# A change to a kernel

A Trainium2 kernel in raw Bass for eight cores. Each change is traced through the code before it is run; then its result is given, and at the end why.

## The inputs

From the reference program:

~~~python
kernel_name = 'mk_prb_d1_jaxref_1024_a08d0b'
def setup_inputs(seed: int = 0):
    np.random.seed(seed)
    _w = jnp.asarray
    def _L0_attn_setup():
        import jax, jax.numpy as jnp
        import numpy as np
        NUM_HEADS = 16
        PAD_ID = 0.0
        key = jax.random.key(seed)
        ks = jax.random.split(key, 9)
        B, T, C = (2, 2048, 1024)
        x = jax.random.normal(ks[0], (B, T, C), dtype=jnp.float32)
        lim = (6.0 / (C + C)) ** 0.5
        def w(k):
            return jax.random.uniform(k, (C, C), dtype=jnp.float32, minval=-lim, maxval=lim)
        def b(k):
            return jax.random.uniform(k, (C,), dtype=jnp.float32)
        return {'x': x, 'wq_w': w(ks[1]), 'wq_b': b(ks[2]), 'wk_w': w(ks[3]), 'wk_b': b(ks[4]), 'wv_w': w(ks[5]), 'wv_b': b(ks[6]), 'wo_w': w(ks[7]), 'wo_b': b(ks[8])}
    _L0_attn_in = _L0_attn_setup()
    def _L0_ffn_setup():
        import jax, jax.numpy as jnp
        import numpy as np
        B, S, D_MODEL, D_HIDDEN = (4, 2048, 1024, 4096)
        def act_quant(x):
            scale = 127.0 / jnp.clip(jnp.max(jnp.abs(x), axis=-1, keepdims=True), 1e-05)
            return jnp.clip(jnp.round(x * scale), -128, 127) / scale
        def weight_quant(w):
            scale = 1.0 / jnp.clip(jnp.mean(jnp.abs(w)), 1e-05)
            return jnp.clip(jnp.round(w * scale), -1, 1) / scale
        def bit_linear(x, w):
            xq = x + jax.lax.stop_gradient(act_quant(x) - x)
            wq = w + jax.lax.stop_gradient(weight_quant(w) - w)
            return jnp.einsum('bsd,hd->bsh', xq, wq)
        def depthwise_conv1d(x_bcl, w, b):
            y = jax.lax.conv_general_dilated(x_bcl, w, window_strides=(1,), padding=[(1, 1)], dimension_numbers=('NCH', 'OIH', 'NCH'), feature_group_count=x_bcl.shape[1])
            return y + b[None, :, None]
        key = jax.random.key(seed)
        ks = jax.random.split(key, 5)
        lim1 = 1.0 / np.sqrt(D_MODEL)
        lim2 = 1.0 / np.sqrt(D_HIDDEN)
        limc = 1.0 / np.sqrt(3.0)
        return {'x': jax.random.normal(ks[0], (B, S, D_MODEL), dtype=jnp.float32), 'w1': jax.random.uniform(ks[1], (D_HIDDEN, D_MODEL), jnp.float32, -lim1, lim1), 'conv_w': jax.random.uniform(ks[2], (D_HIDDEN, 1, 3), jnp.float32, -limc, limc), 'conv_b': jax.random.uniform(ks[3], (D_HIDDEN,), jnp.float32, -limc, limc), 'w2': jax.random.uniform(ks[4], (D_MODEL, D_HIDDEN), jnp.float32, -lim2, lim2)}
    _L0_ffn_in = _L0_ffn_setup()
    _d = {
        "L0_attn_x": _L0_attn_in["x"],
        "L0_attn_wq_w": _L0_attn_in["wq_w"],
        "L0_attn_wq_b": _L0_attn_in["wq_b"],
        "L0_attn_wk_w": _L0_attn_in["wk_w"],
        "L0_attn_wk_b": _L0_attn_in["wk_b"],
        "L0_attn_wv_w": _L0_attn_in["wv_w"],
        "L0_attn_wv_b": _L0_attn_in["wv_b"],
        "L0_attn_wo_w": _L0_attn_in["wo_w"],
        "L0_attn_wo_b": _L0_attn_in["wo_b"],
        "L0_ffn_w1": _L0_ffn_in["w1"],
        "L0_ffn_conv_w": _L0_ffn_in["conv_w"],
        "L0_ffn_conv_b": _L0_ffn_in["conv_b"],
        "L0_ffn_w2": _L0_ffn_in["w2"],
    }
    _x0 = _d["L0_attn_x"]
    _d["L0_attn_x"] = jax.random.normal(jax.random.fold_in(jax.random.key(seed), 1), (8, 2048, 1024), dtype=_x0.dtype)
    del _x0
    return _d
~~~

## The kernel

This version passes the check below. Parts that the changes do not touch are left out, as marked.

~~~python
import numpy as np
import ml_dtypes
from contextlib import ExitStack
import concourse.bass as bass
import concourse.mybir as mybir
from concourse.bass_utils import run_bass_kernel_spmd
from concourse.alu_op_type import AluOpType as OP
F32 = mybir.dt.float32
BF16 = mybir.dt.bfloat16
FP8 = mybir.dt.float8e4
I32 = mybir.dt.int32
RSEED = float(0x5F3759DF)
AF = mybir.ActivationFunctionType
AX = mybir.AxisListType.X
T, C, H, DH, DF = 2048, 1024, 16, 64, 4096
NT = T // 128
NCH = C // 128
NJC = DF // 128
NHP = H // 2
QB = 512
NQB = T // QB
TBS = 512
NTB = T // TBS
M32 = 12582912.0
M64 = 6755399441055744.0
EPS = 1e-5
# ... lines 27 to 29 left out
NP = 5
NB1 = 4
def _build():
    nc = bass.Bass("TRN2", target_bir_lowering=False)
    def din(name, shape, dt=F32):
        return nc.dram_tensor(name, list(shape), dt, kind="ExternalInput").ap()
# ... lines 36 to 45 left out
    out_d = nc.dram_tensor("out", [T, C], F32, kind="ExternalOutput").ap()
    w1q_d = nc.dram_tensor("w1q_stage", [NJC // 2, 128, 2048], FP8, kind="Internal").ap()
    w2q_d = nc.dram_tensor("w2q_stage", [NJC // 2, 128, 2048], FP8, kind="Internal").ap()
    res_d = nc.dram_tensor("res_stage", [T, C], F32, kind="Internal").ap()
    st = ExitStack()
    E = st.enter_context
    semn, cnt = {}, {}
    def sem(name):
        if name not in semn:
            semn[name] = E(nc.semaphore(name))
            cnt[name] = 0
        return semn[name]
    def inc(name, by=1):
        sem(name); cnt[name] += by
        return cnt[name]
    def val(name):
        sem(name); return cnt[name]
    identf = E(nc.sbuf_tensor("identf_s", [128, 128], F32))
    identb = E(nc.sbuf_tensor("identb_s", [128, 128], BF16))
    ones128 = E(nc.sbuf_tensor("ones128_s", [128, 128], F32))
    bqc = E(nc.sbuf_tensor("bqc", [128, 8], F32))
    bkc = E(nc.sbuf_tensor("bkc", [128, 8], F32))
    bvc = E(nc.sbuf_tensor("bvc", [128, 8], F32))
    cws = E(nc.sbuf_tensor("cws", [128, 96], F32))
    cwe = E(nc.sbuf_tensor("cwe_s", [128, 192], F32))
    cbc = E(nc.sbuf_tensor("cbc", [128, 32], F32))
    meff = E(nc.sbuf_tensor("meff", [128, 1], F32))
    meffneg = E(nc.sbuf_tensor("meffneg", [128, 1], F32))
    keep = E(nc.sbuf_tensor("keep", [128, 16], F32))
    negm = E(nc.sbuf_tensor("negm", [128, 16], F32))
    rstd = E(nc.sbuf_tensor("rstd", [128, 16], F32))
    nmr = E(nc.sbuf_tensor("nmr", [128, 16], F32))
    mvar = E(nc.sbuf_tensor("mvar", [128, 2 * 16], F32))
    mvv = mvar.ap().rearrange("p (t k) -> p t k", k=2)
    ln_w = E(nc.sbuf_tensor("ln_w", [128, 4 * 4], F32))
    shc = E(nc.sbuf_tensor("shc", [128, 16], F32))
    bst = E(nc.sbuf_tensor("bst", [128, 2 * 12], F32))
    wsum = E(nc.sbuf_tensor("wsum", [128, 2 * 32], F32))
    sw = E(nc.sbuf_tensor("sw", [128, 2], F32))
    mw = E(nc.sbuf_tensor("mw", [128, 2], F32))
    tiny = E(nc.sbuf_tensor("tiny", [128, 16], F32))
    mx4 = E(nc.sbuf_tensor("mx4", [128, 4], F32))
    rc4 = E(nc.sbuf_tensor("rc4", [128, 4], F32))
    rden = E(nc.sbuf_tensor("rden", [128, 8], F32))
    xqT = E(nc.sbuf_tensor("xqT", [128, NCH * 2048], BF16))
    xqTv = xqT.ap().rearrange("p (c t) -> p c t", c=NCH)
    att = ExitStack()
    A = att.enter_context
    xnT = A(nc.sbuf_tensor("xnT", [128, NCH * 2048], BF16))
    xnTv = xnT.ap().rearrange("p (c t) -> p c t", c=NCH)
    wv_sb = A(nc.sbuf_tensor("wv_sb", [128, 2 * 4096], BF16))
    wqk = A(nc.sbuf_tensor("wqk", [128, 4 * 1024], BF16))
    g_xh = nc.sbuf_tensor("xhead", [128, 8 * 1024], F32); xh = g_xh.__enter__()
    g_xh.__exit__(None, None, None)
    ctx = A(nc.sbuf_tensor("ctx", [128, NCH * 2048], BF16))
    ctxv = ctx.ap().rearrange("p (c t) -> p c t", c=NCH)
    strm = A(nc.sbuf_tensor("strm", [128, 4 * 1024], F32))
    g_z8 = nc.sbuf_tensor("z8", [128, 4 * 1024], FP8); z8 = g_z8.__enter__()
    g_z8.__exit__(None, None, None)
    qbuf = A(nc.sbuf_tensor("qbuf", [128, 2 * 1024], BF16))
    kT = A(nc.sbuf_tensor("kroll", [128, 2 * 2048], BF16))
    kTv = kT.ap().rearrange("p (s t) -> p s t", s=2)
    qz = A(nc.sbuf_tensor("qz", [128, 4 * 1024], BF16))
    v_sb = A(nc.sbuf_tensor("v_sb", [128, NT * H * 65], BF16))
    v_v = v_sb.ap().rearrange("p (t h d) -> p t h d", t=NT, h=H)
    probs = A(nc.sbuf_tensor("probs", [128, NP * 1024], BF16))
    cn = A(nc.sbuf_tensor("cn", [128, 2 * 512], BF16))
    cnv = cn.ap().rearrange("p (s q d) -> p s q d", s=2, q=4)
    psV = A(nc.psum_tensor("psV", [128, 1024], F32))
    psQ = A(nc.psum_tensor("psQ", [128, 1024], F32))
    psS = A(nc.psum_tensor("psS", [128, 2048], F32))
    blk = E(nc.Block())
    def on(engname, fn):
        getattr(blk, engname)(fn)
    def w_src(ch):
        if ch < W1CH:
            r, h = ch // 4, ch % 4
            return w1_d[r * 128:(r + 1) * 128, h * 1024:(h + 1) * 1024]
        return w2_d[(ch - W1CH) * 128:(ch - W1CH + 1) * 128, :]
    NW = W1CH + W2CH
    NIT = NHP * NQB
    NSTEP = NIT * NT
    HS = NT - 5
    jobs = []
    head_after = {i: [] for i in range(NT + 1)}
    for i in range(1, NT + 1):
        if i % 4 == 0:
            head_after[i].append(("k", 0, i // 4 - 1))
        if i == 4:
            head_after[i].append(("q", 0, 0))
        if i == 14:
            head_after[i].append(("q", 1, 0))
        head_after[i].append(("v", i - 1, 0))
        jobs += head_after[i]
    strm_items = []
    for n in range(NT):
        strm_items += [("w", ch) for ch in range(4 * n, 4 * n + 4)] + [("x", n)]
    strm_items.insert(strm_items.index(("x", NT - 1)), ("m", 0))
    strm_items += [("gap", 0)] + [("z", ch) for ch in range(NW)]
    part_us = {"w": [1.2], "x": [0.9, 1.2, 0.9, 1.8], "m": [0.3], "gap": [5.0],
               "z": [0.8, 0.8, 0.9]}
    evac_us = {"k": 0.75, "q": 1.55, "v": 0.6, "t": 0.75, "x": 0.65, "m": 1.0}
    norm_us = 1.5
    n_pieces = {"k": 8, "q": 8, "v": 8, "t": 1, "x": 1, "m": 1}
    last_piece = {k: n - 1 for k, n in n_pieces.items()}
    piece_cost = {"k": 1.0, "q": 1.0, "v": 0.55, "t": 0.3, "x": 0.3, "m": 0.5}
    evac_steps = {"k": 2, "q": 3, "v": 2, "t": 2, "x": 2, "m": 2}
    cap_full = [1.2, 2.4, 2.4, 0.6, 0.6] + [2.0] * 11
    cap_less = [1.0, 2.0, 2.0, 0.4, 0.4] + [1.2] * 11
    due = {}
    for it in range(NIT):
        hp, s0 = it // NQB, it * NT
# ... lines 158 to 163 left out
        for m, job in enumerate(big):
# ... lines 165 to 167 left out
    def place_jobs():
# ... lines 169 to 172 left out
        for step in range(HS, NSTEP):
            cap = cap_full if step < 25 * NT else cap_less
            credit = min(credit + cap[step % NT], 4.0)
            while credit > 0.3:
# ... lines 177 to 186 left out
                if nxt == n_pieces[cur[0]]:
                    ends.append(step)
                    kinds.append(cur[0])
                    cur = None
        assert cur is None and not wait_list, (cur, wait_list)
        return pieces
    step_pieces = place_jobs()
# ... lines 194 to 232 left out
    NJOB = len(jobs)
    J_QKV = max(n for n, j in enumerate(jobs) if j[0] in "kqv") + 1
    J_X = max(n for n, j in enumerate(jobs) if j[0] == "x") + 1
# ... lines 236 to 239 left out
    LNG = [(0, 2), (2, 4), (4, 8), (8, 12), (12, 16)]
    def slot(j):
        n = jidx[j] % 2
        return psQ[:, n * 512:(n + 1) * 512]
    loads = [e for e in strm_items if e[0] in "wxz"]
    lidx = {e: n for n, e in enumerate(loads)}
    def strm_slot(e):
        b = lidx[e] % 4
        return strm[:, b * 1024:(b + 1) * 1024]
# ... lines 249 to 276 left out
                z_store(loads[n - 4][1])
        for ch in range(NW - 4, NW):
            z_store(ch)
    on("sync", a_sync)
    WQST = 16 * (NW // 4)
    def a_gload(g):
        g.memset(qz[:], 0.0).then_inc(sem("qz0"), 1)
        g.wait_ge(sem("x_l1"), 16)
        g.dma_start(out=wv_sb[:, 0:2048], in_=wv_d[0]).then_inc(sem("wv_l0"), 16)
        gv = [0]
        def dep(instr):
            instr.then_inc(sem("gv"), 1)
            gv[0] += 1
            g.wait_ge(sem("gv"), gv[0])
        def rsqrt(p):
            i0, i1 = LNG[p]
            cols = slice(i0, i1)
            ve, y, a, b = (ln_w[:, 4 * k:4 * k + i1 - i0] for k in range(4))
            g.wait_ge(sem("ln_v"), i1)
            dep(g.tensor_scalar(ve, mvv[:, cols, 1], EPS, None, OP.add))
            dep(g.tensor_scalar(y.bitcast(I32), ve.bitcast(I32), -0.5, RSEED, OP.mult, OP.add))
            for r in range(3):
                dep(g.tensor_tensor(a, y, y, OP.mult))
                dep(g.tensor_tensor(b, a, ve, OP.mult))
                dep(g.tensor_scalar(a, b, -0.5, 1.5, OP.mult, OP.add))
                if r < 2:
                    dep(g.tensor_tensor(y, y, a, OP.mult))
            dep(g.tensor_tensor(rstd[:, cols], y, a, OP.mult))
            dep(g.tensor_scalar(negm[:, cols], mvv[:, cols, 0], -1.0, None, OP.mult))
            g.tensor_tensor(nmr[:, cols], negm[:, cols], rstd[:, cols],
                            OP.mult).then_inc(sem("ln_s"), 1)
        for p in range(len(LNG)):
            rsqrt(p)
            if p == 1:
                g.dma_start(out=wqk[:, 1024:2048], in_=wk_d[0]).then_inc(sem("wk_l0"), 16)
                g.dma_start(out=wqk[:, 0:1024], in_=wq_d[0]).then_inc(sem("wq_l0"), 16)
            if p == 2:
                for dst, src in [(bvc[:], bv_d[:]), (cws[:], cw_d[:]), (cbc[:], cb_d[:]),
                                 (cwe[:], cwe_d[:]), (identf[:], idf_d[:]),
                                 (ones128[:], ones128_d[:])]:
                    g.dma_start(out=dst, in_=src).then_inc(sem("cst"), 16)
        g.wait_ge(sem("ln_x"), NT - 2)
        g.dma_start(out=wqk[:, 3072:4096], in_=wk_d[1]).then_inc(sem("wk_l1"), 16)
        g.dma_start(out=wqk[:, 2048:3072], in_=wq_d[1]).then_inc(sem("wq_l1"), 16)
        for n in range(1, 4):
            g.dma_start(out=wv_sb[:, n * 2048:(n + 1) * 2048], in_=wv_d[n]).then_inc(
                sem(f"wv_l{n}"), 16)
        for hp in range(2, NHP):
            o = (hp % 2) * 2048
            g.wait_ge(sem("pq_pe"), jidx[("k", hp - 2, 3)] + 1)
            g.wait_ge(sem("pq_pe"), jidx[("q", 4 * (hp - 2) + 3, 0)] + 1)
            g.dma_start(out=wqk[:, o + 1024:o + 2048], in_=wk_d[hp]).then_inc(
                sem(f"wk_l{hp % 2}"), 16)
            g.dma_start(out=wqk[:, o:o + 1024], in_=wq_d[hp]).then_inc(
                sem(f"wq_l{hp % 2}"), 16)
    on("gpsimd", a_gload)
    def a_scalar_consts(s):
        s.dma_start(out=identb[:], in_=idb_d[:]).then_inc(sem("cstb"), 16)
        for dst, src in [(bqc[:], bq_d[:]), (bkc[:], bk_d[:])]:
            s.dma_start(out=dst, in_=src).then_inc(sem("cstq"), 16)
    on("scalar", a_scalar_consts)
    CST = 16 * 6
    def a_scalar(s):
        def norm(i):
            for p, (i0, i1) in enumerate(LNG):
                if i == i0:
                    s.wait_ge(sem("ln_s"), p + 1)
            if i >= 2:
                s.wait_ge(sem("ln_t"), 2 * (i - 1))
            b = i % 2
            s.activation(out=qbuf[:, b * 1024:(b + 1) * 1024],
                         in_=xh[:, (i % 8) * 1024:(i % 8 + 1) * 1024],
                         func=AF.Identity, bias=nmr[:, i:i + 1],
                         scale=rstd[:, i:i + 1]).then_inc(sem("ln_x"), 1)
        def tile_evac(i):
            for half in range(2):
                n = 2 * i + half
                s.wait_ge(sem("ln_t"), n + 1)
                s.activation(out=xnTv[:, 4 * half:4 * half + 4, i * 128:(i + 1) * 128],
                             in_=psS[:, 1024 + half * 512:1536 + half * 512].rearrange(
                                 "p (c t) -> p c t", c=4),
                             func=AF.Identity).then_inc(sem("ln_e"), 1)
        def exps(i):
            s.wait_ge(sem("p_s"), i + 1)
            if i >= NP:
                s.wait_ge(sem("p_pv"), i - NP + 1)
            b = 0 if i < HS else i % 2
            s.activation(out=probs[:, (i % NP) * 1024:(i % NP + 1) * 1024],
                         in_=psS[:, b * 1024:(b + 1) * 1024],
                         func=AF.Exp, scale=0.125, bias=-B0).then_inc(sem("p_e"), 1)
        for i in range(NT):
            norm(i)
            if i >= 1:
                tile_evac(i - 1)
            if i >= 6:
                exps(i - 6)
        tile_evac(NT - 1)
        for i in range(NT - 6, NSTEP):
            exps(i)
    on("scalar", a_scalar)
    def a_tensor(t):
        t.wait_ge(sem("cstb"), 16)
        def tile_transpose(i):
            t.wait_ge(sem("ln_x"), i + 1)
            b = i % 2
            for half in range(2):
                if i >= 1:
                    t.wait_ge(sem("ln_e"), 2 * i + half - 1)
                for j in range(4):
                    c = 4 * half + j
                    o = 1024 + half * 512 + j * 128
                    mm = t.matmul(psS[:, o:o + 128],
                                  qbuf[:, b * 1024 + c * 128:b * 1024 + (c + 1) * 128],
                                  identb[:], start=True, stop=True)
                mm.then_inc(sem("ln_t"), 1)
        def piece(job, p):
            kind, a, b = job
            if p == 0 and jidx[job] >= 2:
                t.wait_ge(sem("pq_ev"), jidx[job] - 1)
            ps = slot(job)
            if kind == "k":
                if p == 0:
                    t.wait_ge(sem(f"wk_l{a % 2}"), 16 * (a // 2 + 1))
                    if a == 0:
                        t.wait_ge(sem("ln_e"), 8 * (b + 1))
                o = (a % 2) * 2048 + 1024 + p * 128
                mm = t.matmul(ps, wqk[:, o:o + 128], xnTv[:, p, b * 512:(b + 1) * 512],
                              start=(p == 0), stop=(p == 7))
            elif kind == "q":
                hp, qb = a // NQB, a % NQB
                if p == 0:
                    t.wait_ge(sem(f"wq_l{hp % 2}"), 16 * (hp // 2 + 1))
                    if hp == 0:
                        t.wait_ge(sem("ln_e"), 8 * (qb + 1))
                o = (hp % 2) * 2048 + p * 128
                mm = t.matmul(ps, wqk[:, o:o + 128], xnTv[:, p, qb * 512:(qb + 1) * 512],
                              start=(p == 0), stop=(p == 7))
            elif kind == "v":
                if p == 0:
                    t.wait_ge(sem(f"wv_l{b}"), 16)
                    if b == 0:
                        t.wait_ge(sem("ln_e"), 2 * (a + 1))
                mm = t.matmul(ps[:, 0:256], xnTv[:, p, a * 128:(a + 1) * 128],
                              wv_sb[:, b * 2048 + p * 256:b * 2048 + (p + 1) * 256],
                              start=(p == 0), stop=(p == 7))
            elif kind == "t":
                t.wait_ge(sem("cn_w"), 2 * (a + 1))
                for j in range(4):
                    mm = t.matmul(ps[:, j * 128:(j + 1) * 128], cnv[:, a % 2, j, :], identb[:],
                                  start=True, stop=True)
            elif kind == "x":
                t.wait_ge(sem("xq_w"), a + 1)
                for j in range(4):
                    o = (a % 2) * 1024 + (4 * b + j) * 128
                    mm = t.matmul(ps[:, j * 128:(j + 1) * 128], qbuf[:, o:o + 128], identb[:],
                                  start=True, stop=True)
            else:
                t.wait_ge(sem("ws_r"), 1)
                mm = t.matmul(ps[:, 0:2], ones128[:], tiny[:, 2:4], start=True, stop=True)
            if p == last_piece[kind]:
                mm.then_inc(sem("pq_pe"), 1)
        def scores(g):
            it, kc = divmod(g, NT)
            hp = it // NQB
            if 1 <= g < HS:
                t.wait_ge(sem("p_e"), g)
            elif g == HS:
                t.wait_ge(sem("ln_e"), 2 * NT)
            elif g > HS:
                t.wait_ge(sem("p_e"), g - 1)
            b = 0 if g < HS else g % 2
            if kc == 0:
                t.wait_ge(sem("pq_ev"), jidx[("q", it, 0)] + 1)
            if it % NQB == 0 and kc % 4 == 0:
                t.wait_ge(sem("pq_ev"), jidx[("k", hp, kc // 4)] + 1)
            for hh in range(2):
                mm = t.matmul(psS[:, b * 1024 + hh * 512:b * 1024 + (hh + 1) * 512],
                              kTv[:, hp % 2, kc * 128:(kc + 1) * 128],
                              qz[:, (it % 4) * 1024 + hh * 512:(it % 4) * 1024 + (hh + 1) * 512],
                              start=True, stop=True)
            mm.then_inc(sem("p_s"), 1)
        def pv(g):
            it, kc = divmod(g, NT)
            hp = it // NQB
            t.wait_ge(sem("p_e"), g + 1)
            if it % NQB == 0:
                t.wait_ge(sem("pq_ev"), jidx[("v", kc, hp // 2)] + 1)
            for hh in range(2):
                if kc == 0 and it >= 1:
                    t.wait_ge(sem("cn_w"), 2 * (it - 1) + hh + 1)
                for qt in range(4):
                    o = (g % NP) * 1024 + hh * 512 + qt * 128
                    mm = t.matmul(psV[:, hh * 512 + qt * 65:hh * 512 + (qt + 1) * 65],
                                  probs[:, o:o + 128], v_v[:, kc, 2 * hp + hh, :],
                                  start=(kc == 0 and qt == 0), stop=(kc == NT - 1),
                                  skip_group_check=True)
            mm.then_inc(sem("p_pv"), 1)
        for i in range(NT + 1):
            if i < NT:
                tile_transpose(i)
            if i >= 7:
                pv(i - 7)
            for job in head_after[i]:
                for p in range(8):
                    piece(job, p)
            if i >= 5:
                scores(i - 5)
        for i in range(HS, NSTEP):
            if i + 1 < NSTEP:
                scores(i + 1)
            for job, p in step_pieces[i]:
                piece(job, p)
            for g in pv_at[i]:
# ... lines 490 to 493 left out
    def a_vector(v):
        v.memset(tiny[:, 4:5], 1.0).then_inc(sem("p0v"), 1)
        v.wait_ge(sem("p0v"), 1)
        v.tensor_scalar(tiny[:, 0:1], tiny[:, 4:5], 2.0 ** -30, 1.0,
                        OP.add, OP.subtract).then_inc(sem("p0v"), 1)
        v.wait_ge(sem("p0v"), 2)
        v.tensor_scalar(tiny[:, 1:2], tiny[:, 0:1], 2.0 ** 30, None,
                        OP.mult).then_inc(sem("p0v"), 1)
        v.wait_ge(sem("p0v"), 3)
        v.tensor_scalar(meff[:], tiny[:, 1:2], M64, M32,
                        OP.mult, OP.add).then_inc(sem("p0v"), 1)
        v.wait_ge(sem("p0v"), 4)
        v.tensor_scalar(meffneg[:], meff[:], -1.0, None, OP.mult).then_inc(sem("p0v"), 1)
        v.wait_ge(sem("p0v"), 5)
        dv = [0]
        def dep(instr):
            instr.then_inc(sem("dv"), 1)
            dv[0] += 1
        def stats(i):
            b = i % 8
            c = lambda j, k: bst[:, (i % 2) * 12 + j:(i % 2) * 12 + k]
            xt = xh[:, b * 1024:(b + 1) * 1024]
            v.wait_ge(sem(f"x_l{b}"), 16 * (i // 8 + 1))
            v.bn_stats(c(0, 6), xt[:, 0:512])
            dep(v.bn_stats(c(6, 12), xt[:, 512:1024]))
            v.wait_ge(sem("dv"), dv[0])
            dep(v.bn_aggr(mvar[:, 2 * i:2 * i + 2], c(0, 12)))
            v.wait_ge(sem("dv"), dv[0])
            v.tensor_scalar(keep[:, i:i + 1], xt[:, 0:1], mvar[:, 2 * i:2 * i + 1], 0.0,
                            OP.subtract, OP.not_equal).then_inc(sem("ln_v"), 1)
        def evac(job):
            kind, a, b = job
            ps = slot(job)
            v.wait_ge(sem("pq_pe"), jidx[job] + 1)
            if kind == "k":
                if a >= 2:
                    v.wait_ge(sem("p_s"), 64 * (a - 1))
                v.tensor_scalar(kTv[:, a % 2, b * 512:(b + 1) * 512], ps, bkc[:, a:a + 1], None,
                                OP.add).then_inc(sem("pq_ev"), 1)
            elif kind == "q":
                hp, o = a // NQB, (a % 4) * 1024
                if a == 0:
                    v.wait_ge(sem("qz0"), 1)
                if a >= 4:
                    v.wait_ge(sem("p_s"), NT * (a - 3))
                v.tensor_scalar(qz[0:64, o:o + 512], ps[0:64, :], bqc[0:64, hp:hp + 1], None,
                                OP.add)
                v.tensor_scalar(qz[64:128, o + 512:o + 1024], ps[64:128, :],
                                bqc[64:128, hp:hp + 1], None, OP.add).then_inc(sem("pq_ev"), 1)
            elif kind == "v":
                v.tensor_scalar(v_v[:, a, 4 * b:4 * b + 4, 0:64],
                                ps[:, 0:256].rearrange("p (h d) -> p h d", h=4),
                                keep[:, a:a + 1], None, OP.mult)
                v.tensor_copy(v_v[:, a, 4 * b:4 * b + 4, 64:65],
                              keep[:, a:a + 1].unsqueeze(1).to_broadcast([128, 4, 1])
                              ).then_inc(sem("pq_ev"), 1)
            elif kind == "t":
                hp, qb = a // NQB, a % NQB
                v.tensor_scalar(ctxv[:, hp, qb * 512:(qb + 1) * 512], ps, bvc[:, hp:hp + 1], None,
                                OP.add).then_inc(sem("pq_ev"), 1)
            elif kind == "x":
                v.tensor_copy(xqTv[:, 4 * b:4 * b + 4, a * 128:(a + 1) * 128],
                              ps.rearrange("p (c t) -> p c t", c=4)).then_inc(sem("pq_ev"), 1)
            else:
                v.tensor_scalar(mw[:], ps[:, 0:2], 1.0 / (C * DF), 1e-5,
                                OP.mult, OP.max).then_inc(sem("pq_ev"), 1)
                v.wait_ge(sem("pq_ev"), jidx[job] + 1)
                v.reciprocal(sw[:], mw[:])
                v.tensor_scalar(cws[:], cws[:], mw[:, 0:1], None, OP.mult)
                v.tensor_scalar(cwe[:], cwe[:], mw[:, 0:1], None,
                                OP.mult).then_inc(sem("wmv"), 1)
        def norm(it):
            s2 = it % 2
            v.wait_ge(sem("p_pv"), NT * (it + 1))
            if it >= 2:
                v.wait_ge(sem("pq_pe"), jidx[("t", it - 2, 0)] + 1)
            for hh in range(2):
                acc_v = psV[:, hh * 512:hh * 512 + 260].rearrange("p (q d) -> p q d", q=4)
                dep(v.reciprocal(rden[:, 4 * hh:4 * hh + 4], acc_v[:, :, 64:65].rearrange(
                    "p q d -> p (q d)")))
            for hh in range(2):
                acc_v = psV[:, hh * 512:hh * 512 + 260].rearrange("p (q d) -> p q d", q=4)
                v.wait_ge(sem("dv"), dv[0] - 1 + hh)
                v.tensor_tensor(cnv[:, s2, :, hh * 64:(hh + 1) * 64], acc_v[:, :, 0:64],
                                rden[:, 4 * hh:4 * hh + 4].unsqueeze(2).to_broadcast([128, 4, 64]),
                                OP.mult).then_inc(sem("cn_w"), 1)
        def strm_wait(e):
            n = lidx[e]
            v.wait_ge(sem(f"sm_l{n % 4}"), 16 * (n // 4 + 1))
        def strm_task(kind, n, part):
# ... lines 584 to 587 left out
            elif kind == "x":
                xt = strm_slot((kind, n))
                if part == 0:
                    strm_wait((kind, n))
                    v.tensor_scalar(xt, xt, negm[:, n:n + 1], rstd[:, n:n + 1],
                                    OP.add, OP.mult).then_inc(sem("xq_a"), 1)
                elif part == 1:
                    v.wait_ge(sem("xq_a"), 2 * n + 1)
                    dep(v.reduce_max(tiny[:, 5:6], xt, axis=AX, apply_absolute_value=True))
                elif part == 2:
                    v.wait_ge(sem("dv"), dv[0])
                    dep(v.tensor_scalar(tiny[:, 6:7], tiny[:, 5:6], 1e-5, None, OP.max))
                    v.wait_ge(sem("dv"), dv[0])
                    v.tensor_scalar(tiny[:, 7:8], tiny[:, 6:7], 1.0 / 127.0, None, OP.mult)
                    dep(v.reciprocal(tiny[:, 8:9], tiny[:, 6:7]))
                    v.wait_ge(sem("dv"), dv[0])
                    dep(v.tensor_scalar(tiny[:, 9:10], tiny[:, 8:9], 127.0, None, OP.mult))
                else:
                    v.wait_ge(sem("dv"), dv[0])
                    v.tensor_scalar(xt, xt, tiny[:, 9:10], meff[:, 0:1],
                                    OP.mult, OP.add).then_inc(sem("xq_a"), 1)
                    v.wait_ge(sem("xq_a"), 2 * n + 2)
                    if n < 2:
# ... lines 611 to 617 left out
            elif kind == "m":
                v.wait_ge(sem("sm_done"), lidx[("w", NW - 1)] + 1)
                v.reduce_sum(tiny[:, 2:3], wsum[:, 0:W1CH], axis=AX)
                v.reduce_sum(tiny[:, 3:4], wsum[:, W1CH:NW], axis=AX).then_inc(sem("ws_r"), 1)
            else:
                wt = strm_slot((kind, n))
                if part == 0:
                    strm_wait((kind, n))
                    v.wait_ge(sem("wmv"), 1)
                    sc = sw[:, 0:1] if n < W1CH else sw[:, 1:2]
                    v.tensor_scalar(wt, wt, sc, 1.0, OP.mult, OP.min).then_inc(sem("wz"), 1)
                elif part == 1:
                    v.wait_ge(sem("wz"), 2 * n + 1)
                    v.tensor_scalar(wt, wt, -1.0, meff[:, 0:1],
                                    OP.max, OP.add).then_inc(sem("wz"), 1)
                else:
                    v.wait_ge(sem("wz"), 2 * n + 2)
                    if n < 4:
                        v.wait_ge(sem("pq_pe"), J_X)
                    else:
                        v.wait_ge(sem(f"wqst{n % 4}"), 16 * (n // 4))
                    v.tensor_scalar(z8[:, (n % 4) * 1024:(n % 4 + 1) * 1024], wt,
                                    meffneg[:, 0:1], None, OP.add, saturate=False).then_inc(
                                        sem("wqv"), 1)
                    v.engine_nop().then_inc(sem("sm_done"), 1)
        for i in range(NT + 6):
            if i < NT:
                stats(i)
            if i == 5:
                v.wait_ge(sem("cstq"), 16 * 2)
            if 5 <= i:
                for job in head_after[i - 5]:
                    evac(job)
        v.wait_ge(sem("cst"), CST)
        for i in range(HS, NSTEP):
            it, s = divmod(i, NT)
            if s == 1 and it >= 1:
                norm(it - 1)
# ... lines 656 to 663 left out
    psA = E(nc.psum_tensor("psA", [128, 2048], F32))
    psC = E(nc.psum_tensor("psC", [128, 1536], F32))
    psX = E(nc.psum_tensor("psX", [128, 512], F32))
    NHR = 52
    NHQ = 4
    NB2 = 6
    LAG = 6
    LAG_END = 10
    NPAIR = (NTB - 1) * NJC
    NM2 = NPAIR + NJC
    R_END = NPAIR - LAG_END
# ... lines 675 to 681 left out
    NPT = 12
    m1_after = [range(2 + (5 * ti + 1) // 2, 2 + (5 * ti + 6) // 2) for ti in range(NPT)]
    assert m1_after[NPT - 1].stop == NJC
    g_wo = nc.sbuf_tensor("wo_bf", [128, 8 * 1024], BF16); wo_bf = g_wo.__enter__()
    g_wo.__exit__(None, None, None)
    hq = E(nc.sbuf_tensor("hq", [128, NHQ * 512], BF16))
    w2q_sb = E(nc.sbuf_tensor("w2q_sb", [128, NB2 * 2048], FP8))
    xarea = E(nc.sbuf_tensor("xarea", [128, 4 * 1024], F32))
# ... lines 690 to 692 left out
    w1q_sb = E(nc.sbuf_tensor("w1q_sb", [128, NB1 * 2048], FP8))
    ab = E(nc.sbuf_tensor("ab", [128, 4 * 512], F32))
    u_sb = E(nc.sbuf_tensor("u_sb", [128, 3 * 512], F32))
    shb_sb = E(nc.sbuf_tensor("shb_sb", [128, 512], F32))
    h_act = E(nc.sbuf_tensor("h_act", [128, NHR * 512], F32))
    amw = E(nc.sbuf_tensor("amw", [128, 2 * 512], F32))
    dg = amw[:, 512:1024]
    edge = E(nc.sbuf_tensor("edge", [128, NJC * 6], F32))
    def mbank(g):
        return psC[:, (g % 3) * 512:(g % 3) * 512 + 512]
    def gbank(k, j):
        if k == 2 * NTB - 1:
            return psX[:, 0:512] if j == 3 else psC[:, j * 512:(j + 1) * 512]
        return psA[:, j * 512:(j + 1) * 512]
    def h_slot(g):
        return (g + 16) % NHR
    def h_unit(r):
        if r >= NPAIR:
            o = h_slot(r) * 512
            return h_act[:, o:o + 512]
        tb, half, p = r // 32, (r % 32) // 16, r % 16
        o = h_slot(tb * NJC + 2 * p) * 512
        return h_act[:, o:o + 1024].rearrange("p (j t) -> p j t", j=2)[
            :, :, half * 256:(half + 1) * 256]
    def shb_unit(r):
        if r >= NPAIR:
            return shb_sb[:]
        half = (r % 32) // 16
        return shb_sb[:, half * 256:(half + 1) * 256].unsqueeze(1).to_broadcast([128, 2, 256])
    def hq_unit(r):
        o = (r % NHQ) * 512
        if r >= NPAIR:
            return hq[:, o:o + 512]
        return hq[:, o:o + 512].rearrange("p (j t) -> p j t", j=2)
    def w2_load_of(r):
        return r if r < NPAIR else NPAIR + (r - NPAIR) // 2
    def w2_step_after(n):
        return n + 1 if n < NPAIR else NPAIR + 2 * (n - NPAIR) + 2
    NW2 = NPAIR + NJC // 2
    def p5_gload(g):
        g.wait_ge(sem("pq_pe"), J_QKV)
        for cc in range(NCH):
            g.dma_start(out=wo_bf[:, cc * 1024:(cc + 1) * 1024],
                        in_=wo_d[cc * 128:(cc + 1) * 128, :]).then_inc(sem("pj_wo"), 16)
            inc("pj_wo", 16)
    on("gpsimd", p5_gload)
    PJWO = val("pj_wo")
    def p5_gpsimd(g):
        g.wait_ge(sem("pj_bob"), 16)
        for ti in range(NT):
            b = ti % 3
            g.wait_ge(sem(f"pj_xl{b}"), 16 * (ti // 3 + 1))
            g.tensor_tensor(xb[:, b * 1024:(b + 1) * 1024],
                            xb[:, b * 1024:(b + 1) * 1024], bob,
                            OP.add).then_inc(sem("pj_xb"), 1)
        for r in range(NM2):
            g.wait_ge(sem("f_chs"), min(r // NJC, NTB - 1) + 1)
            if r >= 2:
                g.wait_ge(sem("f_q"), r - 1)
            g.tensor_tensor(h_unit(r), h_unit(r), shb_unit(r), OP.mult).then_inc(sem("f_qa"), 1)
    on("gpsimd", p5_gpsimd)
    def p5_scalar(s):
# ... lines 755 to 776 left out
        def silu_one(tb, jc):
            g = tb * NJC + jc
            s.wait_ge(sem("f_cv"), g + 1)
            if g >= NHR:
                tp, jp = divmod(g - NHR, NJC)
                s.wait_ge(sem("f_q"), 32 * tp + 16 + jp // 2 + 1)
            o = h_slot(g) * 512
            s.activation(out=h_act[:, o:o + 512], in_=u_sb[:, (g % 3) * 512:(g % 3 + 1) * 512],
                         func=AF.Silu, bias=cbc[:, jc:jc + 1]).then_inc(sem("f_si"), 1)
        def abs_one(tb, jc):
            g = tb * NJC + jc
            s.wait_ge(sem("f_si"), g + 1)
            if g >= 4:
                s.wait_ge(sem("f_am"), g // 2 - 1)
            o = h_slot(g) * 512
            s.activation(out=ab[:, (g % 4) * 512:(g % 4 + 1) * 512], in_=h_act[:, o:o + 512],
                         func=AF.Abs).then_inc(sem("f_ab"), 1)
        def scale_rows(tb):
            s.wait_ge(sem("f_chb"), tb + 1)
            if tb >= 1:
                s.wait_ge(sem("f_qa"), tb * NJC)
            s.activation(out=shb_sb[:], in_=psX[:, 0:512],
                         func=AF.Identity).then_inc(sem("f_chs"), 1)
        NG = NTB * NJC
# ... lines 801 to 812 left out
    def p5_tensor(t):
        def proj(ti):
            for co in range(2):
                n = ti * 2 + co
                if n >= 4:
                    t.wait_ge(sem("pj_ev"), n - 3)
                for cc in range(NCH):
                    mm = t.matmul(psA[:, (n % 4) * 512:(n % 4) * 512 + 512],
                                  ctxv[:, cc, ti * 128:(ti + 1) * 128],
                                  wo_bf[:, cc * 1024 + co * 512:cc * 1024 + (co + 1) * 512],
                                  start=(cc == 0), stop=(cc == NCH - 1))
                mm.then_inc(sem("pj_o"), 1)
# ... lines 825 to 846 left out
        def mm2_one(k, r, j, jc, col):
            o = (r % NHQ) * 512 + col
            w = (w2_load_of(r) % NB2) * 2048 + (jc % 2) * 1024 + (j % 2) * 512
            return t.matmul(gbank(k, j), hq[:, o:o + 128], w2q_sb[:, w:w + 512],
                            start=(jc == 0), stop=(jc == NJC - 1))
        def w2_wait(r):
            n = w2_load_of(r)
            t.wait_ge(sem(f"f_w2l{n % NB2}"), 16 * (n // NB2 + 1))
# ... lines 855 to 871 left out
        def chain_max(tb):
            t.wait_ge(sem("f_cha"), tb + 1)
            if tb >= 1:
                t.wait_ge(sem("f_chs"), tb)
            for j in range(4):
                mm = t.transpose(psX[:, j * 128:(j + 1) * 128],
                                 amw[:, j * 128:(j + 1) * 128], identf[:])
            mm.then_inc(sem("f_cht"), 1)
        def chain_rows(tb):
            t.wait_ge(sem("f_chd"), 4 * (tb + 1))
            for j in range(4):
                mm = t.matmul(psX[:, j * 128:(j + 1) * 128], ones128[:],
                              dg[:, j * 128:(j + 1) * 128], start=True, stop=True)
            mm.then_inc(sem("f_chb"), 1)
        t.wait_ge(sem("p_e"), NSTEP)
        mm1(0, 0)
        j_t = ("t", NIT - 1, 0)
        t.wait_ge(sem("pq_ev"), jidx[j_t] - 1)
        t.wait_ge(sem("cn_w"), 2 * NIT)
        for j in range(4):
# ... lines 892 to 894 left out
        mm1(0, 1)
        t.wait_ge(sem("pq_ev"), NJOB)
        t.wait_ge(sem("pj_wo"), PJWO)
        for ti in range(NPT):
# ... lines 899 to 955 left out
    def p5_vector(v):
        v.wait_ge(sem("wmv"), 1)
        def evac(ti):
            b = ti % 3
            for co in range(2):
                n = ti * 2 + co
                v.wait_ge(sem("pj_o"), n + 1)
                v.wait_ge(sem("pj_xb"), ti + 1)
                dst = xb[:, b * 1024 + co * 512:b * 1024 + (co + 1) * 512]
                v.tensor_tensor(dst, psA[:, (n % 4) * 512:(n % 4) * 512 + 512], dst,
                                OP.add).then_inc(sem("pj_ev"), 1)
        def conv(tb, jc):
            g = tb * NJC + jc
# ... lines 969 to 971 left out
            if tb == 0:
                v.wait_ge(sem("f_m1"), g + 1)
                v.tensor_tensor(edge[:, jc * 6:jc * 6 + 6], psX[:, jc * 6:jc * 6 + 6],
                                cwe[:, jc * 6:jc * 6 + 6], OP.mult).then_inc(sem("f_e"), 1)
            v.wait_ge(sem("f_c1"), g + 1)
            v.scalar_tensor_tensor(ua[:, 1:512], ps[:, 0:511], cws[:, jc * 3:jc * 3 + 1],
                                   ua[:, 1:512], OP.mult, OP.add).then_inc(sem("f_o2"), 1)
            v.wait_ge(sem("f_o2"), g + 1)
            tap3 = v.scalar_tensor_tensor(ua[:, 0:511], ps[:, 1:512],
# ... lines 981 to 984 left out
            else:
# ... lines 986 to 988 left out
                v.tensor_tensor(ua[:, 511:512], ua[:, 511:512],
                                edge[:, jc * 6 + 1:jc * 6 + 2], OP.add).then_inc(sem("f_cv"), 1)
        def amax(tb, p):
            n = tb * 16 + p
            v.wait_ge(sem("f_ab"), 2 * n + 2)
            pair = ab[:, (n % 2) * 1024:(n % 2 + 1) * 1024]
            if p == 0:
                if tb >= 1:
                    v.wait_ge(sem("f_chb"), tb)
                v.tensor_copy(amw[:], pair).then_inc(sem("f_am"), 1)
            else:
                v.wait_ge(sem("f_am"), n)
                v.tensor_tensor(amw[:], amw[:], pair, OP.max).then_inc(sem("f_am"), 1)
        def amax_fold(tb):
            v.wait_ge(sem("f_am"), 16 * tb + 16)
            v.tensor_tensor(amw[:, 0:512], amw[:, 0:512], amw[:, 512:1024],
                            OP.max).then_inc(sem("f_cha"), 1)
        def chain(tb):
            v.wait_ge(sem("f_cht"), tb + 1)
            v.reduce_max(mx4[:], psX[:, 0:512].rearrange("p (j t) -> p j t", j=4),
                         axis=AX).then_inc(sem("f_v"), 1)
            v.wait_ge(sem("f_v"), 4 * tb + 1)
            v.tensor_scalar(mx4[:], mx4[:], 1e-5, None, OP.max).then_inc(sem("f_v"), 1)
            v.wait_ge(sem("f_v"), 4 * tb + 2)
            v.reciprocal(rc4[:], mx4[:]).then_inc(sem("f_v"), 1)
            v.tensor_scalar(shc[:, tb * 4:tb * 4 + 4], mx4[:], 1.0 / 127.0, mw[:, 1:2],
                            OP.mult, OP.mult).then_inc(sem("f_v"), 1)
            v.wait_ge(sem("f_v"), 4 * tb + 4)
            for j in range(4):
                v.tensor_scalar(dg[:, j * 128:(j + 1) * 128], identf[:], rc4[:, j:j + 1],
                                127.0, OP.mult, OP.mult).then_inc(sem("f_chd"), 1)
        def rnd(r):
            v.wait_ge(sem("f_qa"), r + 1)
            if r >= NHQ:
                v.wait_ge(sem("f_m2"), r - NHQ + 1)
            v.tensor_scalar(hq_unit(r), h_unit(r), meff[:, 0:1], meffneg[:, 0:1],
                            OP.add, OP.add).then_inc(sem("f_q"), 1)
        def finals(k):
            tb, half = k // 2, k % 2
            for j in range(4):
# ... lines 1029 to 1039 left out
                v.scalar_tensor_tensor(osl, gbank(k, j), shc[:, ti:ti + 1], osl,
                                       OP.mult, OP.add).then_inc(sem("f_fin"), 1)
        for ti in range(NPT + 1):
            for jc in (m1_after[ti - 1] if ti >= 1 else range(2)):
# ... lines 1044 to 1086 left out
        def x_load(ti):
            b = ti % 3
            if ti >= 3:
                q.wait_ge(sem(f"pj_st{b}"), 16 * (ti // 3))
            q.dma_start(out=xb[:, b * 1024:(b + 1) * 1024],
                        in_=x_d[ti * 128:(ti + 1) * 128, :]).then_inc(sem(f"pj_xl{b}"), 16)
        def res_store(ti):
            b = ti % 3
            q.wait_ge(sem("pj_ev"), 2 * ti + 2)
            q.dma_start(out=res_d[ti * 128:(ti + 1) * 128, :],
                        in_=xb[:, b * 1024:(b + 1) * 1024]).then_inc(sem(f"pj_st{b}"), 16)
            inc(f"pj_st{b}", 16)
        def w1_load(n):
            b = n % NB1
            if n >= NB1:
                q.wait_ge(sem("f_m1"), 2 * (n - NB1) + 2)
            q.dma_start(out=w1q_sb[:, b * 2048:(b + 1) * 2048],
                        in_=w1q_d[n % (NJC // 2)]).then_inc(sem(f"f_w1l{b}"), 16)
        def w2_load(n):
            if n >= NB2:
                q.wait_ge(sem("f_m2"), w2_step_after(n - NB2))
            q.dma_start(out=w2q_sb[:, (n % NB2) * 2048:(n % NB2 + 1) * 2048],
                        in_=w2q_d[n % 16]).then_inc(sem(f"f_w2l{n % NB2}"), 16)
        def xr_load(k):
            for m in range(2):
                b = (k % 2) * 2 + m
                if k >= 2:
                    q.wait_ge(sem(f"f_st{b}"), 16 * (k // 2))
                ti = 2 * k + m
                q.dma_start(out=xo[:, b * 1024:(b + 1) * 1024],
                            in_=res_d[ti * 128:(ti + 1) * 128, :]).then_inc(sem(f"f_xl{b}"), 16)
        def out_store(k):
            for m in range(2):
                b = (k % 2) * 2 + m
                ti = 2 * k + m
                q.wait_ge(sem("f_fin"), 4 * k + 2 * m + 2)
                q.dma_start(out=out_d[ti * 128:(ti + 1) * 128, :],
                            in_=xo[:, b * 1024:(b + 1) * 1024]).then_inc(sem(f"f_st{b}"), 16)
                inc(f"f_st{b}", 16)
# ... lines 1126 to 1178 left out
_NC_CACHE = [None]
def kernel(L0_attn_x, L0_attn_wq_w, L0_attn_wq_b, L0_attn_wk_w, L0_attn_wk_b,
# ... lines 1181 to 1184 left out
    def colswizzle(w, nb, bw):
        wt = np.asarray(w, dtype=np.float32).T
        return np.ascontiguousarray(
            wt.reshape(8, 128, nb, bw).transpose(2, 1, 0, 3).reshape(nb, 128, 8 * bw))
# ... lines 1189 to 1200 left out
    cwe = f32(np.tile(cw.reshape(128, 32, 3)[:, :, (0, 2)], (1, 1, 3)).reshape(128, 192))
# ... lines 1202 to 1216 left out
~~~

## The check

Each version is built for the chip and then run in the instruction-level simulator with its race detector on. The run must end, and the outputs must be finite and agree with the reference within bounds. A version can fail by a data race, a semaphore race, a deadlock, NaN or inf, wrong values, a read of memory that it has not written, or a refusal by the build. The simulator fills memory that was never written with NaN and refuses most reads of bytes that still belong to an earlier tile. The race detector takes semaphore waits and drains, with what follows from them, as order. Queue order serves between TensorE's matmuls and transposes, except in the row-tile case below; on another engine it does not order a compute instruction's write after an earlier compute instruction's read, whatever the distance. It also counts as data races, when nothing orders them, two engines on one PSUM bank and 32-partition quadrant, reads included; two matmuls from different row tiles of one tiling mode into one bank and quadrant; and two Pool instructions in which different Q7 cores both read or both write the same 16 partitions, the cores being counted from each operand's start partition. A wait on an engine's compute instruction covers its earlier compute instructions. Most reads of SBUF or PSUM bytes last written under another tensor's name are refused, padding included.

## Change 1, to the kernel above

~~~diff
--- before.py
+++ after.py
@@ -77,6 +77,7 @@
     nmr = E(nc.sbuf_tensor("nmr", [128, 16], F32))
     mvar = E(nc.sbuf_tensor("mvar", [128, 2 * 16], F32))
     mvv = mvar.ap().rearrange("p (t k) -> p t k", k=2)
+    hmask = E(nc.sbuf_tensor("hmask", [128, 2], F32))
     ln_w = E(nc.sbuf_tensor("ln_w", [128, 4 * 4], F32))
     shc = E(nc.sbuf_tensor("shc", [128, 16], F32))
     bst = E(nc.sbuf_tensor("bst", [128, 2 * 12], F32))
@@ -125,13 +126,13 @@
     NW = W1CH + W2CH
     NIT = NHP * NQB
     NSTEP = NIT * NT
-    HS = NT - 5
+    HS = NT - 6
     jobs = []
     head_after = {i: [] for i in range(NT + 1)}
     for i in range(1, NT + 1):
         if i % 4 == 0:
             head_after[i].append(("k", 0, i // 4 - 1))
-        if i == 4:
+        if i == 5:
             head_after[i].append(("q", 0, 0))
         if i == 14:
             head_after[i].append(("q", 1, 0))
@@ -142,10 +143,10 @@
         strm_items += [("w", ch) for ch in range(4 * n, 4 * n + 4)] + [("x", n)]
     strm_items.insert(strm_items.index(("x", NT - 1)), ("m", 0))
     strm_items += [("gap", 0)] + [("z", ch) for ch in range(NW)]
-    part_us = {"w": [1.2], "x": [0.9, 1.2, 0.9, 1.8], "m": [0.3], "gap": [5.0],
+    part_us = {"w": [1.2], "x": [0.9, 1.2, 0.5, 1.8], "m": [0.3], "gap": [5.0],
                "z": [0.8, 0.8, 0.9]}
-    evac_us = {"k": 0.75, "q": 1.55, "v": 0.6, "t": 0.75, "x": 0.65, "m": 1.0}
-    norm_us = 1.5
+    evac_us = {"k": 0.75, "q": 1.2, "v": 0.5, "t": 0.75, "x": 0.65, "m": 1.0}
+    norm_us = 1.3
     n_pieces = {"k": 8, "q": 8, "v": 8, "t": 1, "x": 1, "m": 1}
     last_piece = {k: n - 1 for k, n in n_pieces.items()}
     piece_cost = {"k": 1.0, "q": 1.0, "v": 0.55, "t": 0.3, "x": 0.3, "m": 0.5}
@@ -280,7 +281,11 @@
     on("sync", a_sync)
     WQST = 16 * (NW // 4)
     def a_gload(g):
-        g.memset(qz[:], 0.0).then_inc(sem("qz0"), 1)
+        for h in range(2):
+            for m in range(2):
+                g.memset(hmask[64 * m:64 * m + 64, h:h + 1],
+                         1.0 if h == m else 0.0).then_inc(sem("hmask"), 1)
+        g.wait_ge(sem("hmask"), 4)
         g.wait_ge(sem("x_l1"), 16)
         g.dma_start(out=wv_sb[:, 0:2048], in_=wv_d[0]).then_inc(sem("wv_l0"), 16)
         gv = [0]
@@ -368,10 +373,10 @@
             norm(i)
             if i >= 1:
                 tile_evac(i - 1)
-            if i >= 6:
-                exps(i - 6)
+            if i >= 7:
+                exps(i - 7)
         tile_evac(NT - 1)
-        for i in range(NT - 6, NSTEP):
+        for i in range(NT - 7, NSTEP):
             exps(i)
     on("scalar", a_scalar)
     def a_tensor(t):
@@ -474,13 +479,13 @@
         for i in range(NT + 1):
             if i < NT:
                 tile_transpose(i)
-            if i >= 7:
-                pv(i - 7)
+            if i >= 8:
+                pv(i - 8)
             for job in head_after[i]:
                 for p in range(8):
                     piece(job, p)
-            if i >= 5:
-                scores(i - 5)
+            if i >= 6:
+                scores(i - 6)
         for i in range(HS, NSTEP):
             if i + 1 < NSTEP:
                 scores(i + 1)
@@ -532,21 +537,25 @@
                                 OP.add).then_inc(sem("pq_ev"), 1)
             elif kind == "q":
                 hp, o = a // NQB, (a % 4) * 1024
-                if a == 0:
-                    v.wait_ge(sem("qz0"), 1)
                 if a >= 4:
                     v.wait_ge(sem("p_s"), NT * (a - 3))
-                v.tensor_scalar(qz[0:64, o:o + 512], ps[0:64, :], bqc[0:64, hp:hp + 1], None,
-                                OP.add)
-                v.tensor_scalar(qz[64:128, o + 512:o + 1024], ps[64:128, :],
-                                bqc[64:128, hp:hp + 1], None, OP.add).then_inc(sem("pq_ev"), 1)
+                if a == 0:
+                    v.wait_ge(sem("hmask"), 4)
+                v.scalar_tensor_tensor(
+                    qz[:, o:o + 1024].rearrange("p (h t) -> p h t", h=2),
+                    ps.unsqueeze(1).to_broadcast([128, 2, 512]), bqc[:, hp:hp + 1],
+                    hmask[:].unsqueeze(2).to_broadcast([128, 2, 512]),
+                    OP.add, OP.mult).then_inc(sem("pq_ev"), 1)
             elif kind == "v":
-                v.tensor_scalar(v_v[:, a, 4 * b:4 * b + 4, 0:64],
+                ev = v.tensor_scalar(v_v[:, a, 4 * b:4 * b + 4, 0:64],
                                 ps[:, 0:256].rearrange("p (h d) -> p h d", h=4),
                                 keep[:, a:a + 1], None, OP.mult)
-                v.tensor_copy(v_v[:, a, 4 * b:4 * b + 4, 64:65],
-                              keep[:, a:a + 1].unsqueeze(1).to_broadcast([128, 4, 1])
-                              ).then_inc(sem("pq_ev"), 1)
+                if b == 0:
+                    v.tensor_copy(v_v[:, a, :, 64:65],
+                                  keep[:, a:a + 1].unsqueeze(1).to_broadcast([128, H, 1])
+                                  ).then_inc(sem("pq_ev"), 1)
+                else:
+                    ev.then_inc(sem("pq_ev"), 1)
             elif kind == "t":
                 hp, qb = a // NQB, a % NQB
                 v.tensor_scalar(ctxv[:, hp, qb * 512:(qb + 1) * 512], ps, bvc[:, hp:hp + 1], None,
@@ -567,13 +576,11 @@
             v.wait_ge(sem("p_pv"), NT * (it + 1))
             if it >= 2:
                 v.wait_ge(sem("pq_pe"), jidx[("t", it - 2, 0)] + 1)
+            dep(v.reciprocal(rden[:].rearrange("p (h q) -> p h q", h=2),
+                             psV.ap().rearrange("p (h c) -> p h c", h=2)[:, :, 64:260:65]))
             for hh in range(2):
                 acc_v = psV[:, hh * 512:hh * 512 + 260].rearrange("p (q d) -> p q d", q=4)
-                dep(v.reciprocal(rden[:, 4 * hh:4 * hh + 4], acc_v[:, :, 64:65].rearrange(
-                    "p q d -> p (q d)")))
-            for hh in range(2):
-                acc_v = psV[:, hh * 512:hh * 512 + 260].rearrange("p (q d) -> p q d", q=4)
-                v.wait_ge(sem("dv"), dv[0] - 1 + hh)
+                v.wait_ge(sem("dv"), dv[0])
                 v.tensor_tensor(cnv[:, s2, :, hh * 64:(hh + 1) * 64], acc_v[:, :, 0:64],
                                 rden[:, 4 * hh:4 * hh + 4].unsqueeze(2).to_broadcast([128, 4, 64]),
                                 OP.mult).then_inc(sem("cn_w"), 1)
@@ -596,12 +603,10 @@
                     dep(v.reduce_max(tiny[:, 5:6], xt, axis=AX, apply_absolute_value=True))
                 elif part == 2:
                     v.wait_ge(sem("dv"), dv[0])
-                    dep(v.tensor_scalar(tiny[:, 6:7], tiny[:, 5:6], 1e-5, None, OP.max))
+                    dep(v.tensor_scalar(tiny[:, 7:8], tiny[:, 5:6], 1e-5, 1.0 / 127.0,
+                                        OP.max, OP.mult))
                     v.wait_ge(sem("dv"), dv[0])
-                    v.tensor_scalar(tiny[:, 7:8], tiny[:, 6:7], 1.0 / 127.0, None, OP.mult)
-                    dep(v.reciprocal(tiny[:, 8:9], tiny[:, 6:7]))
-                    v.wait_ge(sem("dv"), dv[0])
-                    dep(v.tensor_scalar(tiny[:, 9:10], tiny[:, 8:9], 127.0, None, OP.mult))
+                    dep(v.reciprocal(tiny[:, 9:10], tiny[:, 7:8]))
                 else:
                     v.wait_ge(sem("dv"), dv[0])
                     v.tensor_scalar(xt, xt, tiny[:, 9:10], meff[:, 0:1],
@@ -640,13 +645,13 @@
                                     meffneg[:, 0:1], None, OP.add, saturate=False).then_inc(
                                         sem("wqv"), 1)
                     v.engine_nop().then_inc(sem("sm_done"), 1)
-        for i in range(NT + 6):
+        for i in range(NT + 8):
             if i < NT:
                 stats(i)
-            if i == 5:
+            if i == 7:
                 v.wait_ge(sem("cstq"), 16 * 2)
-            if 5 <= i:
-                for job in head_after[i - 5]:
+            if 7 <= i:
+                for job in head_after[i - 7]:
                     evac(job)
         v.wait_ge(sem("cst"), CST)
         for i in range(HS, NSTEP):
~~~

### Trace

1. The hunks, in order.
 - `hmask` [128, 2] F32 in SBUF is new.
 - `HS` goes from 11 to 10. The job `("q", 0, 0)` moves from head 4 to head 5.
 - The cost tables for x part 2, q, v and `norm_us` change.
 - `a_gload`: the `qz` memset and `qz0` give way to four `hmask` memsets and a semaphore `hmask` that reaches 4.
 - `a_scalar`: `exps(i-6)` becomes `exps(i-7)`, and the tail starts at NT-7 = 9.
 - `a_tensor`: `pv(i-8)` and `scores(i-6)`.
 - q evacuation: one `scalar_tensor_tensor` over 1024 columns of `qz`. v evacuation: column 64 is written for all heads when b == 0.
 - `norm`: one reciprocal over `psV`, and both multiplies wait on `dv[0]`.
 - x part 2: two dependent operations through `tiny` 7 and 9.
 - Vector head: evacuations lag by 7, and the range is NT+8.

2. `hmask`. Column 0 is 1 on partitions 0-63 and 0 on 64-127; column 1 is the reverse. Each memset increments `hmask`, and the reader does `v.wait_ge(sem("hmask"), 4)` at a == 0. All four writes are complete before the first read, under the same name. Vector program order behind that wait serves later q jobs. The buffer grows each partition by 8 bytes; the total cannot be formed from the printed lines.

3. q evacuation. The output is `qz[:, o:o+1024]` as [128, 2, 512]. in0 is `ps`, repeated with step 0, and is the only PSUM tensor. in1 is `hmask` in SBUF and the scalar is `bqc`. The PSUM page of the Trainium skill allows one tensor input from PSUM, so the operands are legal. Partitions 0-63 get q in the first 512 columns and 0 in the second; partitions 64-127 get the reverse. Does anything else need the zeroed `qz`? Both halves of each slot are now written by its own job before `pq_ev`, so no unwritten bytes remain. Reuse for a >= 4 keeps `p_s >= NT*(a-3)`, which covers all 16 score steps of iteration a-4.

4. v evacuation. b == 0 writes column 64 of heads 0-15 from `keep`. For b >= 1, `ev` carries the increment itself, so each job still adds one to `pq_ev`. Heads of later pairs read the ones column from the b == 0 job of the same kc. That job was waited for by `pv` in iteration 0, and later waits on larger `pq_ev` values cover it. Closed.

5. `norm`. `64:260:65` gives columns 64, 129, 194, 259, four per half, which matches h = 2 and q = 4. `rden` is overwritten while an earlier multiply could still read it? The wait `p_pv >= NT*(it+1)` follows `pv` at kc == 0, which waited for `cn_w` up to 2*it, so those reads have completed. Both multiplies wait for the full `dv` count.

6. x part 2. max then times 1/127 goes into `tiny[:,7]`, then `wait_ge(dv)`, then its reciprocal into `tiny[:,9]`. That is 127/max up to rounding. Part 3 waits on `dv` before reading it. Lines 611 to 617 are left out and may read `tiny` 7, whose meaning is unchanged.

7. Head order, checked for a cycle. Tensor trip 6 runs `scores(0)`, which needs the q job of head 5. Vector evacuates it at trip 12, after `stats(12)`, whose x slot 4 can be free once `norm(4)` is done. Scalar reaches `exps(0)` at trip 7, after `norm(7)` and `tile_evac(6)`, so `norm(4)` is past. Tensor trip 7 runs `scores(1)` with `p_e >= 1`, given at scalar trip 7. Tensor trip 8 transposes tile 8, which needs `norm(8)`, then `pv(0)`. Scalar trip 8 starts once `exps(0)` is over. A middle trip, 10: `scores(4)` needs `("k",0,1)` of head 8, evacuated at vector trip 15, where `stats(15)` needs `norm(7)`; scalar has passed it. The x loads in `a_sync` are left out. The printed waits form no cycle.

8. Handover at HS. The passing code had HS = 11, so `b = 0 if g < HS else g % 2` gave b = 1 at g = 11. That is the half of `psS` that tile transposes used (columns 1024 to 2047). The wait `ln_e >= 2*NT` was the right one for it. With HS = 10, g = 10 gives b = 10 % 2 = 0, which is columns 0 to 1023.

9. What lies in columns 0 to 1023 before `scores(10)`? `scores(9)` wrote them at tensor trip 15, and `exps(9)` reads them (9 < HS, so b = 0). The wait in `scores(10)` is the branch `elif g == HS: t.wait_ge(sem("ln_e"), 2 * NT)`, so `ln_e >= 32`, with no `p_e` wait. The branch `1 <= g < HS` with `p_e >= g` no longer applies to g = 10.

10. Does `ln_e >= 32` cover `exps(9)`? Scalar trip 15 runs `norm(15)`, `tile_evac(14)`, `exps(8)`. Then `tile_evac(NT - 1)` raises `ln_e` to 32, and only after it does the tail start with `exps(9)`. So `ln_e = 32` comes from an instruction ahead of `exps(9)` and does not cover it.

11. Other waits ahead of `scores(10)` on the tensor queue, trip 16: no transpose. `pv(8)` waits `p_e >= 9`, which covers exps 0 to 8 only. The head 16 jobs `("k",0,3)` and `("v",15,0)` wait on `wk_l0`, `wv_l0`, `ln_e` and `pq_ev`. The vector evacuations behind `pq_ev`, and what stands ahead of them on that queue, wait on `pq_pe`, loads, `cstq`, `hmask` and Vector's own `p0v` and `dv`, none on `p_e`. In `scores(10)` kc = 10, so neither `pq_ev` branch fires. Nothing requires `p_e >= 10`. `exps(9)` itself waits only for `p_s >= 10` and `p_pv >= 5`.

12. The result is a TensorE write to banks 0 and 1 of `psS` against a ScalarE read of the same banks and quadrants, unordered. The Trainium skill's PSUM page calls for a semaphore guard by bank and quadrant between these engines. In a run, no wait keeps `scores(10)` from starting before `exps(9)` has ended.

13. The rest of the handover. `scores(11)` goes to b = 1 behind `p_e >= 10`, and `ln_e` was already waited for. `scores(12)` waits `p_e >= 11`, which covers `exps(10)`. The head ends with `pv(8)`; the continuation through `pv_at` is left out. Only the g = HS step is open.

14. Weighing: the new mask, the fused reciprocal and the shifted lags hold on the printed lines. The parity of HS breaks the double buffer's first step, and no wait orders `scores(10)` after `exps(9)`. A race detector should report this PSUM conflict on any schedule, before wrong probabilities could be compared. The forecast is a data race on `psS`.

Verdict before the run: it fails with a data race (chance of passing: 4 in 100).

### Result

The version failed with a data race.

~~~text
PsumBankConflict: PSUM bank conflict (core 0): PE WRITE(psS) and the earlier Activation READ(psS) both use PSUM bank 4, partitions 0-31, and nothing orders them: the earlier instruction is Activation instruction #61 and engine PE is only synchronized with Activation instructions through #60.
Prior Instruction I-819 : ACT Activation out=[dt.bfloat16@probs_set+4096:[[5120, 128], [1, 1024]]] in=[dt.float32@psS_set:[[2048, 128], [1, 1024]], -20, 0.125, 0] func=ActivationFunctionType.Exp  update:S[p_e]++1
Current Instruction I-2867 :  PE Matmult out=[dt.float32@psS_set:[[2048, 128], [1, 512]]] in=[dt.bfloat16@qz_set:[[4096, 128], [1, 512]], dt.bfloat16@kroll_set+1280:[[4096, 128], [1, 128]]] start_tensor_calc=True stop_tensor_calc=True tile_size=(128, 128) tile_position=(0, 0) 
~~~

## Trying a fix

Steps 8 to 12 found this fault. The `probs_set+4096` read is `exps(9)`, Activation #61; `kroll_set+1280` marks `scores(10)`. Its `ln_e` wait reaches only #60, the second half of `tile_evac(15)`. The handover needs the other half of `psS`, in writer and reader alike.

~~~diff
--- before.py
+++ after.py
@@ -366,5 +366,5 @@
             if i >= NP:
                 s.wait_ge(sem("p_pv"), i - NP + 1)
-            b = 0 if i < HS else i % 2
+            b = 0 if i < HS else (i - HS + 1) % 2
             s.activation(out=probs[:, (i % NP) * 1024:(i % NP + 1) * 1024],
                          in_=psS[:, b * 1024:(b + 1) * 1024],
@@ -450,5 +450,5 @@
             elif g > HS:
                 t.wait_ge(sem("p_e"), g - 1)
-            b = 0 if g < HS else g % 2
+            b = 0 if g < HS else (g - HS + 1) % 2
             if kc == 0:
                 t.wait_ge(sem("pq_ev"), jidx[("q", it, 0)] + 1)
~~~

Step 10 now takes columns 1024 to 2047, freed by `ln_e >= 32`; step 11 takes columns 0 to 1023 behind `p_e >= 10`, which covers `exps(9)`. Later steps alternate, each behind the exp of two steps before. No count or space changes. The remaining risk is a fault the early stop hid: the left-out `pv_at` schedule, readers of `tiny`, or the new q evacuation. The printed waits hold, so passing is likely. Chance of passing: 87 in 100.

The patched version passed the check.

The run confirms the pair and the cure for the simulator; the patched version was not run on a chip. The patch cures the fault with the waits already there, adds no order and gives up no overlap or part of the change. "The handover needs the other half" is too strong: on half 0, a wait for `p_e >= 10` beside the `ln_e` wait would serve too. No hunk was tested alone.

## Why change 1 failed

Two engines that use one PSUM bank and quadrant need an order between them; the check and the Trainium skill's PSUM page both give this rule. Before the change `HS` was 11, so the step guarded by `ln_e` alone wrote the half that the tile evacuations read, while `scores(10)` still waited for `p_e >= 10`. On a chip (not run) the page describes `PSUM_COLLISION` with wrong read data, and the scores could be overwritten before they are read.

The trace in hindsight. The forecast was right, and by the real cause. Steps 8 to 11 decided it, and they hold. The patched version's pass also settles, for the simulator, the doubts about `hmask`, the broadcast PSUM input, the strided reciprocal and the ones column. Step 7 left the x loads in `a_sync` open, step 6 the unseen lines 611 to 617, and step 13 the `pv_at` continuation; that pass shows no failure there either. No second fault appeared.

To carry over. When a change moves the step at which a PSUM double buffer starts to alternate by `g % 2`, recompute which half the first step writes, and check that its special wait covers the last reader of that half.
